# A change to a kernel

A Trainium2 kernel in raw Bass. Each change is traced through the code before it is run; then its result is given, and at the end why.

## The inputs

From the reference program:

~~~python
kernel_name = 'mk_macaron_d1_jaxref_r8_b7d470'
_drawn_inputs = setup_inputs
def setup_inputs(seed: int=0):
    np.random.seed(seed)
    _w = jnp.asarray
    def _L0_attn_setup():
        import jax, jax.numpy as jnp
        import numpy as np
        B, T, C = (4, 512, 128)
        H = 16
        D = C // H
        W_SCALE = 0.02
        key = jax.random.key(seed)
        ks = jax.random.split(key, 9)
        inp = {'x': jax.random.normal(ks[0], (B, T, C), dtype=jnp.float32)}
        for i, nm in enumerate(['q', 'k', 'v', 'o']):
            inp[f'W{nm}'] = jax.random.normal(ks[1 + i], (C, C), dtype=jnp.float32) * W_SCALE
            inp[f'b{nm}'] = jnp.zeros((C,), dtype=jnp.float32)
        return inp
    _L0_attn_in = _L0_attn_setup()
    def _L0_ffn_setup():
        import jax, jax.numpy as jnp
        import numpy as np
        E = 8
        K = 2
        CAP_FACTOR = 1.0
        key = jax.random.key(seed)
        k0, k1, k2, k3 = jax.random.split(key, 4)
        B, S, M, H = (4, 256, 128, 512)
        x = jax.random.normal(k0, (B, S, M), jnp.float32)
        wg = jax.random.normal(k1, (M, E), jnp.float32) * 0.02
        w1 = jax.random.normal(k2, (E, M, H), jnp.float32) * 0.02
        b1 = jnp.zeros((E, H), jnp.float32)
        w2 = jax.random.normal(k3, (E, H, M), jnp.float32) * 0.02
        b2 = jnp.zeros((E, M), jnp.float32)
        return {'x': x, 'wg': wg, 'w1': w1, 'b1': b1, 'w2': w2, 'b2': b2}
    _L0_ffn_in = _L0_ffn_setup()
    _d = {'L0_attn_x': _L0_attn_in['x'], 'L0_attn_Wq': _L0_attn_in['Wq'], 'L0_attn_bq': _L0_attn_in['bq'], 'L0_attn_Wk': _L0_attn_in['Wk'], 'L0_attn_bk': _L0_attn_in['bk'], 'L0_attn_Wv': _L0_attn_in['Wv'], 'L0_attn_bv': _L0_attn_in['bv'], 'L0_attn_Wo': _L0_attn_in['Wo'], 'L0_attn_bo': _L0_attn_in['bo'], 'L0_ffn_wg': _L0_ffn_in['wg'], 'L0_ffn_w1': _L0_ffn_in['w1'], 'L0_ffn_b1': _L0_ffn_in['b1'], 'L0_ffn_w2': _L0_ffn_in['w2'], 'L0_ffn_b2': _L0_ffn_in['b2']}
    _x0 = _d['L0_attn_x']
    _d['L0_attn_x'] = jax.random.normal(jax.random.fold_in(jax.random.key(seed), 1), (8, 512, 128), dtype=_x0.dtype)
    del _x0
    return _d
def setup_inputs(seed=0):
    import zlib
    import numpy as np
    out = dict(_drawn_inputs(seed))
    spreads = {'L0_attn_bq': (0.0, 2.0),
     'L0_attn_bk': (0.0, 2.0),
     'L0_attn_bv': (0.0, 0.369),
     'L0_attn_bo': (0.0, 0.1),
     'L0_ffn_b1': (0.0, 0.381),
     'L0_ffn_b2': (0.0, 0.1)}
    factors = {'L0_attn_Wq': 37.826, 'L0_attn_Wk': 23.844, 'L0_attn_Wv': 8.0}
    for name, (base, spread) in spreads.items():
        noise = np.random.default_rng([zlib.crc32(name.encode()), seed]).standard_normal(out[name].shape)
        drawn = base * np.exp(spread * noise) if base else spread * noise
        out[name] = jnp.asarray(drawn.astype(out[name].dtype))
    for name, factor in factors.items():
        out[name] = (out[name] * factor).astype(out[name].dtype)
    return out
~~~

## The kernel

This version passes the check below. Parts that the changes do not touch are left out, as marked.

~~~python
import concourse.bass as bass
from concourse import mybir
from contextlib import ExitStack
F32 = mybir.dt.float32
F32R = mybir.dt.float32r
BF16 = mybir.dt.bfloat16
I32 = mybir.dt.int32
ALU = mybir.AluOpType
ACT = mybir.ActivationFunctionType
AX = mybir.AxisListType.X
P = 128
NB, SEQ, C = 8, 512, 128
N = NB * SEQ
NT = N // P
GT = SEQ // P
NG = NT // GT
E, K, H = 8, 2, 512
HC = H // P
CAP = K * N // E
NCH = CAP // P
NSB = E * CAP // 512
HEADS, HD = 16, 8
EPS = 1e-5
FAR = -3e38
RSQRT_SEED = 1597463007.0
class Chain:
    def __init__(self, eng, sem):
        self.eng, self.sem, self.n, self.turns = eng, sem, 0, 0
    def add(self, ins):
        ins.then_inc(self.sem, 1)
        self.n += 1
    def wait(self):
        self.eng.wait_ge(self.sem, self.turns + self.n)
    def then(self, ins):
        self.add(ins)
        self.wait()
    def enter(self, i, count):
        self.start, self.count, self.turns = self.n, count, i * count
    def leave(self, turns):
        assert self.n - self.start == self.count, (self.n - self.start, self.count)
        self.n, self.turns = self.start + turns * self.count, 0
def macaron(nc, x_in, Wq, bq, Wk, bk, Wv, bv, Wo, bo, wg, w1, b1, w2, b2, out):
    ctx = ExitStack()
    with ctx:
        def sb(name, shape, dt=F32):
            return ctx.enter_context(nc.sbuf_tensor(name, shape, dt))
        def scoped(stage, name, shape, dt=F32):
            return stage.enter_context(nc.sbuf_tensor(name, shape, dt))
        def sem(name):
            return ctx.enter_context(nc.semaphore(name))
        def sems(name, n):
            return [sem(f"{name}{i}") for i in range(n)]
        xf = x_in.rearrange("b s c -> (b s) c")
        of = out.rearrange("b s c -> (b s) c")
        xn_dram = nc.dram_tensor("xn_dram", (N, C), F32, kind="Internal").ap()
        y_dram = nc.dram_tensor("y_dram", (E * CAP, C), F32, kind="Internal").ap()
        def rows(dram, at, tiles=GT):
            return dram[bass.ds(at, tiles * P), :].rearrange("(t p) c -> p t c", p=P)
        ident = sb("ident", [P, P])
        tri = sb("tri", [P, P], BF16)
        ones_bf = sb("ones_bf", [P, P], BF16)
        iota_lo = sb("iota_lo", [P, P])
        prefer = sb("prefer", [P, E])
        iota_hi = sb("iota_hi", [P, NCH])
        expert_base = sb("expert_base", [P, E])
        token_id = sb("token_id", [P, NT])
        carry = sb("carry", [P, E, K * NT])
        head_mask = sb("head_mask", [P, HEADS])
        block_mask = sb("block_mask", [P, P])
        ones_row = sb("ones_row", [2, P])
        ones2 = sb("ones2", [2, P], F32R)
        part01 = sb("part01", [2, 2])
        wg_sb = sb("wg_sb", [P, E])
        WT = sb("WT", [P, 4, C])
        bcol = sb("bcol", [P, E * HC + E + 1])
        nbq = sb("nbq", [P, 1])
        brow = sb("brow", [2, 3, C])
        bhi = sb("bhi", [2, 3, C], F32R)
        blo = sb("blo", [2, 3, C], F32R)
        bsum = sb("bsum", [2, 3, C])
        bpair = sb("bpair", [2, 3, C], F32R)
        wres = sb("wres", [P, E, 4, H], F32R)
        wst = [sb(f"wst{i}", [P, 4, H], F32R) for i in range(2)]
        x_sb = sb("x_sb", [P, NT, C])
        stats = sb("stats", [P, NT, 6])
        mean = sb("mean", [P, NT])
        nw = sb("nw", [P, 5, NT])
        rstd = sb("rstd", [P, NT])
        nmr = sb("nmr", [P, NT])
        gate = sb("gate", [P, K, NT])
        slot = sb("slot", [P, K, NT], I32)
        gidx = sb("gidx", [P, E * NCH], I32)
        bank = [ctx.enter_context(nc.psum_tensor(f"bank{i}", [P, 512], F32)) for i in range(8)]
        consts = sem("consts")
        const_chain = sem("const_chain")
        small_in = sems("small_in", 3)
        x_arrived = sems("x_arrived", 2)
        stats_done = sems("stats_done", 2)
        exp_raw_in = sems("exp_raw_in", 2)
        exp_hi = sem("exp_hi")
        exp_lo = sem("exp_lo")
        WT_ps = sem("WT_ps")
        WT_sb = sem("WT_sb")
        bpair_done = sem("bpair_done")
        dve_step = sem("dve_step")
        act_step = sem("act_step")
        rstd_done = sem("rstd_done")
        norm_dve = sem("norm_dve")
        norm_act = sem("norm_act")
        turned = sems("turned", 2)
        xnT_out = sems("xnT_out", 2)
        logits_done = sems("logits_done", 2)
        xn_stored = sems("xn_stored", 2)
        gap_done = sem("gap_done")
        exp_gap = sem("exp_gap")
        onehot_done = sem("onehot_done")
        counts_done = sem("counts_done")
        lo_ready = sem("lo_ready")
        lo_used = sem("lo_used")
        inverse_done = sem("inverse_done")
        gathered = sems("gathered", 4)
        w_loaded = sems("w_loaded", 2)
        xT_ready = sem("xT_ready")
        xh_ready = sem("xh_ready")
        xl_ready = sem("xl_ready")
        h_ready = sems("h_ready", HC)
        hf_ready = sems("hf_ready", HC)
        hh_ready = sems("hh_ready", HC)
        hl_ready = sems("hl_ready", HC)
        up_done = sem("up_done")
        yT_ready = sem("yT_ready")
        ytr_ready = sem("ytr_ready")
        y_ready = sem("y_ready")
# ... lines 134 to 149 left out
            ch.then(dve.tensor_scalar(y.bitcast(I32), v.bitcast(I32), -0.5, RSQRT_SEED, ALU.mult, ALU.add))
            for turn in range(3):
                ch.then(dve.tensor_tensor(a, y, y, ALU.mult))
                ch.then(dve.tensor_tensor(a, a, half, ALU.mult))
                ch.then(dve.scalar_tensor_tensor(out_ap if turn == 2 else y, a, 1.5, y, ALU.add, ALU.mult))
            ch.then(dve.scalar_tensor_tensor(nmr_ap, mean_ap, -1.0, out_ap, ALU.mult, ALU.mult))
        NBIAS = E * HC + E + 1
        class Route:
            def __init__(self, f, stage):
                self.f = f
                new = lambda name, shape, dt=F32: scoped(stage, f"{name}_{f}", shape, dt)
                self.L = new("logits", [P, NT, E])
                self.w = new("ranked", [P, NT, E])
                self.m = new("first", [P, NT])
                self.m2 = new("second", [P, NT])
                self.top = new("top", [P, NT])
                self.gap = new("gap", [P, NT])
                self.e2 = new("exp_gap_sb", [P, NT])
                self.choice = new("choice", [P, E, K, NT], BF16)
                self.pos = new("pos", [P, E, K * NT])
                self.cum = new("cum", [P, E, K * NT])
                self.base = new("base", [P, K * NT])
                self.at = new("at", [P, K * NT])
                self.at_i = new("at_i", [P, K * NT], I32)
                self.valid = new("valid", [P, K * NT])
                self.slotf = new("slotf", [P, K * NT])
                self.lof = new("lof", [P, K * NT])
                self.hif = new("hif", [P, K * NT])
                self.hi_oh = new("hi_oh", [P, K * NT, NCH])
                self.hi_tok = new("hi_tok", [P, K * NT, E * NCH], F32R)
                self.lo = new("lo", [P, 8, P], F32R)
                self.xns = new("xns", [P, 2, GT, C])
                self.xnT = new("xnT", [P, 2, SEQ])
            def sync(self, sp):
                f = self.f
                with sp.Fori(0, NG // 2) as i:
                    for u in range(2):
                        g = 2 * i + u
                        sp.wait_ge(norm_dve, NG * f + g + 1)
                        sp.wait_ge(norm_act, NG * f + g + 1)
                        sp.dma_start(rows(xn_dram, g * SEQ), self.xns[:, u]).then_inc(xn_stored[u], 16)
                for e in range(2):
                    if f == 0:
                        sp.wait_ge(exp_lo, e + 1)
                    sp.dma_start(wst[e][:].bitcast(F32), wres[:, e].bitcast(F32)).then_inc(w_loaded[e], 16)
                for u in range(2):
                    sp.wait_ge(xn_stored[u], 16 * NG // 2 * (f + 1))
                    sp.wait_ge(w_loaded[u], 16 * (E // 2 * f + 1))
            def scalar(self, act):
                f = self.f
                act.wait_ge(rstd_done, f + 1)
                with act.Fori(0, NG // 2) as i:
                    for u in range(2):
                        g = 2 * i + u
                        act.wait_ge(xn_stored[u], 16 * (NG // 2 * f + i))
                        act.wait_ge(turned[u], NG // 2 * f + i)
                        act.wait_ge(rstd_done, f + 1)
                        t = GT * g + GT - 1
                        nc.scalar.activation(self.xns[:, u, GT - 1], x_sb[:, bass.ds(t, 1), :].rearrange("p a c -> p (a c)"), ACT.Identity,
                                             bias=nmr[:, bass.ds(t, 1)], scale=rstd[:, bass.ds(t, 1)]).then_inc(norm_act, 1)
                    for u in range(2):
                        act.wait_ge(turned[u], NG // 2 * f + i + 1)
                        act.wait_ge(logits_done[u], NG // 2 * f + i)
                        nc.scalar.copy(self.xnT[:, u], bank[u][:]).then_inc(xnT_out[u], 1)
                act.wait_ge(gap_done, f + 1)
                nc.scalar.activation(self.e2[:], self.gap[:], ACT.Exp).then_inc(exp_gap, 1)
            def tensor(self, pe):
                f = self.f
                with pe.Fori(0, NG // 2) as i:
                    for u in range(2):
                        g = 2 * i + u
                        pe.wait_ge(norm_dve, NG * f + g + 1)
                        pe.wait_ge(norm_act, NG * f + g + 1)
                        pe.wait_ge(xnT_out[u], NG // 2 * f + i)
                        for t in range(GT):
                            last = nc.tensor.transpose(bank[u][:, t * P:(t + 1) * P], self.xns[:, u, t], ident[:])
                        last.then_inc(turned[u], 1)
                    for u in range(2):
                        g = 2 * i + u
                        pe.wait_ge(xnT_out[u], NG // 2 * f + i + 1)
                        for t in range(GT):
                            last = nc.tensor.matmul(bank[2][:, bass.ds((GT * g + t) * E, E)], self.xnT[:, u, t * P:(t + 1) * P],
                                                    wg_sb[:], start=True, stop=True)
                        last.then_inc(logits_done[u], 1)
                pe.wait_ge(onehot_done, f + 1)
                flat = self.choice[:].rearrange("p e k t -> p (e k t)")
                nc.tensor.matmul(bank[3][:], tri[:], flat, start=True, stop=True)
                nc.tensor.matmul(bank[4][:], ones_bf[:], flat, start=True, stop=True).then_inc(counts_done, 1)
                for j in range(K * NT):
                    pe.wait_ge(lo_ready, K * NT * f + j + 1)
                    nc.tensor.matmul(bank[5][:, 0:E * NCH], self.lo[:, j % 8], self.hi_tok[:, j],
                                     start=(j == 0), stop=(j == K * NT - 1)).then_inc(lo_used, 1)
            def vector(self, dve, ch):
                f = self.f
                layer_norm_scalars(ch, dve, stats, mean[:], rstd[:], nmr[:], [nw[:, q] for q in range(4)])
                dve.tensor_copy(nw[:, 4, 0:1], nmr[:, 0:1]).then_inc(rstd_done, 1)
                with dve.Fori(0, NG // 2) as i:
                    for u in range(2):
                        g = 2 * i + u
                        dve.wait_ge(xn_stored[u], 16 * (NG // 2 * f + i))
                        dve.wait_ge(turned[u], NG // 2 * f + i)
                        for tt in range(GT - 1):
                            t = GT * g + tt
                            last = dve.tensor_scalar(self.xns[:, u, tt], x_sb[:, bass.ds(t, 1), :].rearrange("p a c -> p (a c)"),
                                                     mean[:, bass.ds(t, 1)], rstd[:, bass.ds(t, 1)], ALU.subtract, ALU.mult)
                        last.then_inc(norm_dve, 1)
                for u in range(2):
# ... lines 257 to 311 left out
                gf = lambda k: gate[:, k]
                ch.then(dve.tensor_scalar(self.top[:], e2[:], 1.0, None, ALU.add))
                ch.then(dve.reciprocal(gap[:], self.top[:]))
                vk = lambda k: self.valid[:, k * NT:(k + 1) * NT]
                ch.add(dve.scalar_tensor_tensor(gf(0), gap[:], 0.5, vk(0), ALU.mult, ALU.mult))
                ch.then(dve.tensor_tensor(e2[:], e2[:], gap[:], ALU.mult))
                ch.then(dve.scalar_tensor_tensor(gf(1), e2[:], 0.5, vk(1), ALU.mult, ALU.mult))
                dve.wait_ge(lo_used, K * NT * (f + 1))
                ch.then(dve.tensor_copy(gidx[:], bank[5][:, 0:E * NCH]))
        class Experts:
            def __init__(self, f, stage):
                self.f, self.b = f, NSB * f
                new = lambda name, shape, dt=F32: scoped(stage, f"{name}_{f}", shape, dt)
                self.xg = new("xg", [P, 4, GT, C])
                self.xh = new("xh", [P, 2, 512], F32R)
                self.xl = new("xl", [P, 2, 512], F32R)
                self.hf = new("hf", [P, HC, 512])
                self.hh = new("hh", [P, 2, HC, 512], F32R)
                self.hl = new("hl", [P, 2, HC, 512], F32R)
                self.yT = new("yT", [P, 512])
                self.y_sb = new("y_sb", [P, 2, GT, C])
            def schedule(self, eng, step, warm=2):
                step(0, 0)
                step(0, 1)
                with eng.Fori(0, 3) as i:
                    for r in range(2, 6):
                        step(i, r)
                for r in range(2, 6):
                    step(3, r)
            @staticmethod
            def has(i, r, d):
                if isinstance(i, int):
                    return 0 <= 4 * i + r - d < NSB
                return True
            def sync(self, sp):
                def step(i, r):
                    s = 4 * i + r
                    if self.has(i, r, 2):
                        sp.wait_ge(y_ready, self.b + s - 1)
                        sp.dma_start(rows(y_dram, (s - 2) * 512), self.y_sb[:, r % 2]).then_inc(y_stored[r % 2], 16)
                    if r % 2 == 0 and not (isinstance(i, int) and (s < 2 or s + 2 >= NSB)):
                        slot_ = (r // 2 + 1) % 2
                        sp.wait_ge(hl_free, self.b + s)
                        sp.dma_start(wst[slot_][:].bitcast(F32), wres[:, bass.ds(2 * i + r // 2 + 1, 1)].rearrange("p a w n -> p (a w) n").bitcast(F32)).then_inc(w_loaded[slot_], 16)
                self.schedule(sp, step)
                for u in range(2):
                    sp.wait_ge(y_stored[u], 16 * NSB // 2 * (self.f + 1))
            def gpsimd(self, gp):
                for s in range(NSB):
                    S = self.b + s
                    if S >= 4:
                        gp.wait_ge(xT_ready, S - 3)
                    for t in range(GT):
                        j = GT * s + t
                        gp.indirect_dma_start(out=self.xg[:, s % 4, t], out_offset=None, in_=xn_dram,
                                              in_offset=bass.IndirectOffsetOnAxis(ap=gidx[:, j:j + 1], axis=0)).then_inc(gathered[s % 4], 16)
            def tensor(self, pe):
                f, b = self.f, self.b
                def turn(i, r):
                    pe.wait_ge(gathered[r % 4], 64 * (4 * f + i + r // 4 + 1))
                    pe.wait_ge(xl_ready, b + 4 * i + r)
                    for t in range(GT):
                        last = nc.tensor.transpose(bank[0][:, t * P:(t + 1) * P], self.xg[:, r % 4, t], ident[:])
                    last.then_inc(xT_ready, 1)
                def up(i, r, c):
                    w = wst[(r // 2) % 2]
                    s = 4 * i + r
                    if c == 0:
                        pe.wait_ge(xl_ready, b + s + 1)
                        pe.wait_ge(w_loaded[(r // 2) % 2], 16 * (4 * f + i + r // 4 + 1))
                    pe.wait_ge(hf_ready[c], b + s)
                    at = slice(c * P, (c + 1) * P)
                    nc.tensor.matmul(bank[1 + c][:], w[:, 0, at], self.xh[:, r % 2], start=True, stop=False)
                    nc.tensor.matmul(bank[1 + c][:], w[:, 0, at], self.xl[:, r % 2], start=False, stop=False)
                    nc.tensor.matmul(bank[1 + c][:], w[:, 2, at], self.xh[:, r % 2], start=False, stop=True).then_inc(h_ready[c], 1)
                def down(i, r, c):
                    w = wst[(r // 2) % 2]
                    s = 4 * i + r
                    pe.wait_ge(hl_ready[c], b + s + 1)
                    if c == 0:
                        pe.wait_ge(yT_ready, b + s)
                    at = slice(c * P, (c + 1) * P)
                    nc.tensor.matmul(bank[5][:], w[:, 1, at], self.hh[:, r % 2, c], start=(c == 0), stop=False)
                    nc.tensor.matmul(bank[5][:], w[:, 1, at], self.hl[:, r % 2, c], start=False, stop=False)
                    last = nc.tensor.matmul(bank[5][:], w[:, 3, at], self.hh[:, r % 2, c], start=False, stop=(c == HC - 1))
                    if c == HC - 1:
                        last.then_inc(hl_free, 1)
                def back(i, r):
                    s = 4 * i + r
                    pe.wait_ge(yT_ready, b + s + 1)
                    pe.wait_ge(y_ready, b + s)
                    for t in range(GT):
                        last = nc.tensor.transpose(bank[6][:, t * P:(t + 1) * P], self.yT[:, t * P:(t + 1) * P], ident[:])
                    last.then_inc(ytr_ready, 1)
                def step(i, r):
                    for c in range(HC):
                        if self.has(i, r, 0):
                            up(i, r, c)
                        if c == 0 and self.has(i, r, 2):
                            back(i, r - 2)
                        if self.has(i, r, 1):
                            down(i, r - 1, c)
                        if c == 0 and self.has(i, r, -1):
                            turn(i, r + 1)
                turn(0, 0)
                self.schedule(pe, step)
            def scalar(self, act):
                f, b = self.f, self.b
                def high(i, r):
                    act.wait_ge(xT_ready, b + 4 * i + r + 1)
                    nc.scalar.copy(self.xh[:, r % 2], bank[0][:]).then_inc(xh_ready, 1)
                def step(i, r):
                    s = 4 * i + r
                    if self.has(i, r, 2):
                        act.wait_ge(hl_free, b + s - 1)
                        act.wait_ge(ytr_ready, b + s - 2)
                        e = 2 * i + (r - 2) // 2
                        act.wait_ge(WT_sb, 2)
                        nc.scalar.activation(self.yT[:], bank[5][:], ACT.Identity,
                                             bias=bcol[:, bass.ds(E * HC + e, 1)]).then_inc(yT_ready, 1)
                    for c in range(HC):
                        if self.has(i, r, 0):
                            act.wait_ge(h_ready[c], b + s + 1)
                            act.wait_ge(hl_ready[c], b + s)
                            e = 2 * i + r // 2
                            bias = bcol[:, bass.ds(HC * e + c, 1)]
                            act.wait_ge(WT_sb, 2)
                            one = nc.scalar.activation(self.hf[:, c], bank[1 + c][:], ACT.Relu, bias=bias)
                            if c == HC - 1:
                                one = nc.scalar.activation(self.hh[:, r % 2, c], bank[1 + c][:], ACT.Relu, bias=bias)
                            one.then_inc(hf_ready[c], 1)
                        if c == 0 and self.has(i, r, -1):
                            high(i, r + 1)
                high(0, 0)
                self.schedule(act, step)
            def vector(self, dve):
                f, b = self.f, self.b
                def low(i, r):
                    dve.wait_ge(xh_ready, b + 4 * i + r + 1)
                    dve.tensor_tensor(self.xl[:, r % 2], bank[0][:], self.xh[:, r % 2].bitcast(F32), ALU.subtract).then_inc(xl_ready, 1)
                def step(i, r):
                    s = 4 * i + r
                    here = self.has(i, r, 0)
                    def h_high(c):
                        dve.wait_ge(hf_ready[c], b + s + 1)
                        dve.tensor_copy(self.hh[:, r % 2, c], self.hf[:, c]).then_inc(hh_ready[c], 1)
                    def h_low(c):
                        if c < HC - 1:
                            dve.wait_ge(hh_ready[c], b + s + 1)
                        else:
                            dve.wait_ge(hf_ready[c], b + s + 1)
                        dve.tensor_tensor(self.hl[:, r % 2, c], self.hf[:, c], self.hh[:, r % 2, c].bitcast(F32), ALU.subtract).then_inc(hl_ready[c], 1)
                    if here:
                        h_high(0)
                    if self.has(i, r, 2):
                        u = r % 2
                        dve.wait_ge(ytr_ready, b + s - 1)
                        dve.wait_ge(y_stored[u], 16 * (8 * f + 2 * i + (r - 2) // 2))
                        dve.tensor_copy(self.y_sb[:, u].rearrange("p t c -> p (t c)"), bank[6][:]).then_inc(y_ready, 1)
                    if here:
                        h_low(0)
                    if self.has(i, r, -1):
                        low(i, r + 1)
                    if here:
                        h_high(1)
                        h_high(2) if False else None
                        h_low(1)
                        h_high(2)
                        h_low(2)
                        h_low(3)
                low(0, 0)
# ... lines 483 to 504 left out
        class Attention:
# ... lines 506 to 526 left out
            def gather(self, gp):
                f = self.f
                for n in range(NG):
                    u = n % 2
                    if f * NG + n >= 2:
                        gp.wait_ge(yg_used[u], (NG * f + n) // 2)
                    for k in range(K):
                        for t in range(GT):
                            gp.indirect_dma_start(out=self.yg[:, u, k, t], out_offset=None, in_=y_dram,
                                                  in_offset=bass.IndirectOffsetOnAxis(ap=slot[:, k, GT * n + t:GT * n + t + 1], axis=0)).then_inc(yg_in[u], 16)
            def tensor(self, pe):
                def turn(u, n, i):
                    pe.wait_ge(a_norm, n + 1)
                    pe.wait_ge(a_anT, n)
                    for t in range(GT):
                        last = nc.tensor.transpose(bank[0][:, t * P:(t + 1) * P], self.an[:, u, t], ident[:])
                    last.then_inc(a_turned, 1)
# ... lines 544 to 556 left out
                def keysum(u, n, i):
                    pe.wait_ge(a_kk, n + 1)
                    pe.wait_ge(ones_col, 1)
                    pe.wait_ge(a_vact, n + 1)
                    pe.wait_ge(a_kvs, n)
                    for t in range(GT):
                        last = nc.tensor.matmul(bank[4][:, 0:C + 1], self.kk[:, u, t], self.vv[:, u, t], start=(t == 0), stop=(t == GT - 1))
                    last.then_inc(a_kv, 1)
                def query(u, n, i):
                    pe.wait_ge(a_kvs, n + 1)
                    pe.wait_ge(a_qT, n + 1)
                    pe.wait_ge(a_at, n)
                    for t in range(GT):
                        at = slice(t * P, (t + 1) * P)
                        nc.tensor.matmul(bank[5][:, at], self.qT[:, u, at], self.kv[:, u, 0:C], start=True, stop=True)
                        last = nc.tensor.matmul(bank[6][:, t * HEADS:(t + 1) * HEADS], self.qT[:, u, at],
                                                self.kv[:, u, C:C + HEADS], start=True, stop=True)
                    last.then_inc(a_num, 1)
                def turn_out(u, n, i):
                    pe.wait_ge(a_at, n + 1)
                    pe.wait_ge(a_atT, n)
                    for t in range(GT):
                        last = nc.tensor.transpose(bank[7][:, t * P:(t + 1) * P], self.an[:, u, t], ident[:])
                    last.then_inc(a_att, 1)
                def project(u, n, i):
                    pe.wait_ge(a_atT, n + 1)
                    pe.wait_ge(a_x2, n)
                    pe.wait_ge(a_qact, 2 * i + 2)
                    for t in range(GT):
                        at = slice(t * P, (t + 1) * P)
                        nc.tensor.matmul(bank[1][:, at], self.atT[:, u, at], WT[:, 3], start=True, stop=False)
                        last = nc.tensor.matmul(bank[1][:, at], ones2[:], bpair[:, 2], start=False, stop=True)
                    last.then_inc(a_o, 1)
# ... lines 590 to 593 left out
            def scalar(self, act, ch):
                def norm(u, n, i):
                    act.wait_ge(a_x1, i + 1)
                    for t in range(GT):
                        q = GT * u + t
                        last = nc.scalar.activation(self.an[:, u, t], self.x1[:, u, t], ACT.Identity,
                                                    bias=self.rsa[:, 1, q:q + 1], scale=self.rsa[:, 0, q:q + 1])
                    last.then_inc(a_norm, 1)
                def anT_out(u, n, i):
                    act.wait_ge(a_turned, n + 1)
                    nc.scalar.copy(self.anT[:, u], bank[0][:]).then_inc(a_anT, 1)
                def q_act(u, n, i):
                    act.wait_ge(a_q, n + 1)
                    bias = bcol[:, NBIAS - 1:NBIAS]
                    ch.add(nc.scalar.activation(self.ex[:, u], bank[1][:], ACT.Relu, bias=nbq[:], scale=-1.0))
                    nc.scalar.activation(self.re_[:, u], bank[1][:], ACT.Relu, bias=bias)
                    ch.wait()
                    nc.scalar.activation(self.ex[:, u], self.ex[:, u], ACT.Exp, scale=-1.0).then_inc(a_qact, 1)
                def k_act(u, n, i):
                    act.wait_ge(a_k, n + 1)
                    act.wait_ge(a_qT, n + 1)
                    ch.add(nc.scalar.activation(self.ex[:, u], bank[2][:], ACT.Relu, scale=-1.0))
                    nc.scalar.activation(self.re_[:, u], bank[2][:], ACT.Relu)
                    ch.wait()
                    nc.scalar.activation(self.ex[:, u], self.ex[:, u], ACT.Exp, scale=-1.0).then_inc(a_kact, 1)
                    nc.scalar.copy(self.vv[:, u, :, 0:C], bank[3][:].rearrange("p (t c) -> p t c", c=C)).then_inc(a_vact, 1)
                def atT_out(u, n, i):
                    act.wait_ge(a_att, n + 1)
                    nc.scalar.copy(self.atT[:, u], bank[7][:]).then_inc(a_atT, 1)
                with act.Fori(0, NG // 2) as i:
                    ch.enter(i, 4)
                    for part in (norm, anT_out, q_act, k_act, atT_out):
                        for u in range(2):
                            part(u, 2 * i + u, i)
                ch.leave(NG // 2)
            def front(self, dve, ch, i):
                for u in range(2):
                    n = 2 * i + u
                    dve.wait_ge(yg_in[u], 128 * (i + 1))
                    for t in range(GT):
                        tt = GT * n + t
                        xt = x_sb[:, bass.ds(tt, 1), :].rearrange("p a c -> p (a c)")
                        ch.add(dve.scalar_tensor_tensor(self.x1[:, u, t], self.yg[:, u, 0, t], gate[:, 0, bass.ds(tt, 1)], xt, ALU.mult, ALU.add))
                    ch.wait()
                    for t in range(GT):
                        tt = GT * n + t
                        ch.add(dve.scalar_tensor_tensor(self.x1[:, u, t], self.yg[:, u, 1, t], gate[:, 1, bass.ds(tt, 1)], self.x1[:, u, t], ALU.mult, ALU.add))
                    dve.tensor_copy(self.nwa[:, 4, 0:1], self.yg[:, u, 1, GT - 1, 0:1]).then_inc(yg_used[u], 1)
                ch.wait()
# ... lines 643 to 648 left out
            FRONT = 16 + 8 + 7 + 3 + 9 + 1
            def vector(self, dve, ch):
                def q_sum(u, n, i):
                    dve.wait_ge(a_qact, n + 1)
                    dve.tensor_tensor(self.qT[:, u], self.ex[:, u], self.re_[:, u], ALU.add).then_inc(a_qT, 1)
                def k_sum(u, n, i):
                    dve.wait_ge(a_kact, n + 1)
                    dve.tensor_tensor(self.kk[:, u].rearrange("p t c -> p (t c)"), self.ex[:, u], self.re_[:, u], ALU.add).then_inc(a_kk, 1)
                def kv_mask(u, n, i):
                    dve.wait_ge(a_kv, n + 1)
                    ch.add(dve.tensor_tensor(self.kv[:, u, 0:C], bank[4][:, 0:C], block_mask[:], ALU.mult))
                    ch.add(dve.tensor_tensor(self.kv[:, u, C:C + HEADS], head_mask[:], bank[4][:, C:C + 1].to_broadcast([P, HEADS]), ALU.mult))
                    ch.wait()
                    dve.tensor_copy(self.nwa[:, 4, 1:2], self.kv[:, u, 0:1]).then_inc(a_kvs, 1)
                def divide(u, n, i):
                    dve.wait_ge(a_num, n + 1)
                    ch.then(dve.tensor_scalar(self.den[:, u], bank[6][:, 0:GT * HEADS].rearrange("p (t h) -> p t h", h=HEADS), 1e-6, None, ALU.max))
                    ch.then(dve.reciprocal(self.den[:, u], self.den[:, u]))
                    dve.tensor_tensor(self.an[:, u].rearrange("p t (h d) -> p (t h) d", d=HD), bank[5][:].rearrange("p (a d) -> p a d", d=HD),
                                      self.den[:, u].rearrange("p t h -> p (t h)").unsqueeze(2).to_broadcast([P, GT * HEADS, HD]), ALU.mult).then_inc(a_at, 1)
                def residual(u, n, i):
                    dve.wait_ge(a_o, n + 1)
                    ch.add(dve.tensor_tensor(x_sb[:, bass.ds(GT * n, GT), :], bank[1][:].rearrange("p (t c) -> p t c", c=C), self.x1[:, u], ALU.add))
                    ch.wait()
                    dve.tensor_copy(self.nwa[:, 4, 2:3], self.x1[:, u, 0, 0:1]).then_inc(a_x2, 1)
                    for t in range(GT):
                        at = bass.ds(GT * n + t, 1)
                        ch.add(dve.bn_stats(stats[:, at].rearrange("p a s -> p (a s)"), x_sb[:, at].rearrange("p a c -> p (a c)")))
                with dve.Fori(0, NG // 2) as i:
# ... lines 678 to 685 left out
        def dve_chain(dve):
            if chain[0] is None:
                chain[0] = Chain(dve, dve_step)
            chain[0].eng = dve
            return chain[0]
        with ExitStack() as stage, nc.Block() as block:
            route = Route(0, stage)
            wexp_raw = scoped(stage, "wexp_raw", [P, 2, 2, H])
            wraw = scoped(stage, "wraw", [P, 4, C])
            brows = scoped(stage, "brows", [NBIAS, P])
            @block.sync
            def _(sp):
                with sp.Fori(0, NG // 2) as i:
                    for u in range(2):
                        sp.wait_ge(x_arrived[u], 16 * i)
                        sp.dma_start(x_sb[:, bass.ds((2 * i + u) * GT, GT), :], rows(xf, (2 * i + u) * SEQ)).then_inc(x_arrived[u], 16)
                with sp.Fori(0, E // 2) as i:
                    for u in range(2):
                        e = 2 * i + u
                        sp.wait_ge(exp_lo, 2 * i)
                        sp.dma_start(wexp_raw[:, u, 0], w1[bass.ds(e, 1)].rearrange("a m h -> m (a h)")).then_inc(exp_raw_in[u], 16)
                        sp.dma_start(wexp_raw[:, u, 1].rearrange("p (c m) -> p c m", m=C),
                                     w2[bass.ds(e, 1)].rearrange("a (c p) m -> p (a c) m", p=P)).then_inc(exp_raw_in[u], 16)
                route.sync(sp)
            @block.gpsimd
            def _(gp):
                ch = Chain(gp, const_chain)
                ch.add(nc.gpsimd.memset(ident[:], 0.0))
                ch.add(nc.gpsimd.memset(tri[:], 1.0))
                ch.add(nc.gpsimd.memset(head_mask[:], 1.0))
                ch.add(nc.gpsimd.memset(ones_row[:], 1.0))
                ch.add(nc.gpsimd.memset(part01[:], 0.0))
                ch.add(nc.gpsimd.memset(ones_bf[:], 1.0))
                ch.then(nc.gpsimd.memset(carry[:], 1.0))
                fl = dict(allow_small_or_imprecise_dtypes=True)
                ch.add(nc.gpsimd.affine_select(out=ident[:], in_=ident[:], compare_op=ALU.not_equal, fill=1.0, base=0, pattern=[[-1, P]], channel_multiplier=1))
                ch.add(nc.gpsimd.affine_select(out=tri[:], in_=tri[:], compare_op=ALU.is_ge, fill=0.0, base=0, pattern=[[1, P]], channel_multiplier=-1))
                ch.add(nc.gpsimd.affine_select(out=part01[:], in_=part01[:], compare_op=ALU.not_equal, fill=1.0, base=0, pattern=[[-1, 2]], channel_multiplier=1))
                ch.add(nc.gpsimd.memset(carry[:, :, 0:1], 0.0))
                ch.then(nc.gpsimd.affine_select(out=head_mask[:], in_=head_mask[:], compare_op=ALU.is_ge, fill=0.0, base=0, pattern=[[-HD, HEADS]], channel_multiplier=1))
                ch.then(nc.gpsimd.affine_select(out=head_mask[:], in_=head_mask[:], compare_op=ALU.is_ge, fill=0.0, base=HD - 1, pattern=[[HD, HEADS]], channel_multiplier=-1))
                ch.add(nc.gpsimd.tensor_copy(block_mask[:].rearrange("p (h d) -> p h d", d=HD), head_mask[:].unsqueeze(2).to_broadcast([P, HEADS, HD])))
                ch.add(nc.gpsimd.iota(iota_lo[:], pattern=[[1, P]], base=0, channel_multiplier=0, **fl))
                ch.add(nc.gpsimd.iota(prefer[:], pattern=[[-1, E]], base=E, channel_multiplier=0, **fl))
                ch.add(nc.gpsimd.iota(iota_hi[:], pattern=[[P, NCH]], base=0, channel_multiplier=0, **fl))
                ch.add(nc.gpsimd.iota(expert_base[:], pattern=[[CAP, E]], base=0, channel_multiplier=0, **fl))
                ch.then(nc.gpsimd.iota(token_id[:], pattern=[[P, NT]], base=0, channel_multiplier=1, **fl))
                nc.gpsimd.tensor_copy(ones2[:], ones_row[:]).then_inc(consts, 1)
                with gp.Fori(0, E // 2) as i:
                    for u in range(2):
                        gp.wait_ge(exp_hi, 2 * i + u + 1)
                        w = wres[:, bass.ds(2 * i + u, 1)].rearrange("p a w n -> p (a w) n")
                        nc.gpsimd.tensor_tensor(w[:, 2:4], wexp_raw[:, u], w[:, 0:2].bitcast(F32), ALU.subtract).then_inc(exp_lo, 1)
            @block.scalar
            def _(act):
                for j, W in enumerate((Wq, Wk, Wv, Wo)):
                    act.dma_start(wraw[:, j], W).then_inc(small_in[0], 16)
                act.dma_start(wg_sb[:], wg).then_inc(small_in[2], 16)
                act.dma_start(brows[0:E * HC], b1.rearrange("e (c p) -> (e c) p", p=P)).then_inc(small_in[1], 16)
                act.dma_start(brows[E * HC:E * HC + E], b2).then_inc(small_in[1], 16)
                act.dma_start(brows[NBIAS - 1:NBIAS], bq.rearrange("(a n) -> a n", a=1)).then_inc(small_in[1], 16)
                for j, bias in enumerate((bk, bv, bo)):
                    for row in range(2):
                        act.dma_start(brow[row:row + 1, j], bias.rearrange("(a n) -> a n", a=1)).then_inc(small_in[1], 16)
                act.wait_ge(WT_ps, 1)
                nc.scalar.copy(WT[:].rearrange("p w c -> p (w c)"), bank[6][:]).then_inc(WT_sb, 1)
                nc.scalar.copy(bcol[:], bank[7][:, 0:NBIAS])
                nc.scalar.mul(nbq[:], bank[7][:, NBIAS - 1:NBIAS], -1.0).then_inc(WT_sb, 1)
                with act.Fori(0, E // 2) as i:
                    for u in range(2):
                        act.wait_ge(exp_raw_in[u], 32 * (i + 1))
                        w = wres[:, bass.ds(2 * i + u, 1)].rearrange("p a w n -> p (a w) n")
                        nc.scalar.copy(w[:, 0:2], wexp_raw[:, u]).then_inc(exp_hi, 1)
                route.scalar(act)
            @block.tensor
            def _(pe):
                pe.wait_ge(consts, 1)
                pe.wait_ge(small_in[0], 64)
                for j in range(4):
                    nc.tensor.transpose(bank[6][:, j * P:(j + 1) * P], wraw[:, j], ident[:])
                pe.wait_ge(small_in[1], 16 * 9)
                nc.tensor.transpose(bank[7][:, 0:NBIAS], brows[:], ident[0:NBIAS, 0:NBIAS]).then_inc(WT_ps, 1)
                pe.wait_ge(small_in[2], 16)
                route.tensor(pe)
            @block.vector
            def _(dve):
                ch = dve_chain(dve)
                with dve.Fori(0, NG // 2) as i:
                    ch.enter(i, 2 * GT)
                    for u in range(2):
                        g = 2 * i + u
                        dve.wait_ge(x_arrived[u], 16 * (i + 1))
                        for t in range(GT):
                            at = bass.ds(GT * g + t, 1)
                            ch.add(dve.bn_stats(stats[:, at].rearrange("p a s -> p (a s)"), x_sb[:, at].rearrange("p a c -> p (a c)")))
                ch.leave(NG // 2)
                ch.wait()
                dve.wait_ge(consts, 1)
                dve.wait_ge(small_in[1], 16 * 9)
                ch.then(dve.tensor_copy(bhi[:], brow[:]))
                ch.add(dve.tensor_tensor(blo[:], brow[:], bhi[:].bitcast(F32), ALU.subtract))
                ch.then(dve.tensor_scalar(bsum[:], bhi[:].bitcast(F32), part01[:, 0:1], None, ALU.mult))
                ch.then(dve.scalar_tensor_tensor(bpair[:], blo[:].bitcast(F32), part01[:, 1:2], bsum[:], ALU.mult, ALU.add))
                route.vector(dve, ch)
        def experts_block(f):
            with ExitStack() as stage, nc.Block() as block:
                experts = Experts(f, stage)
                @block.sync
                def _(sp):
                    experts.sync(sp)
                @block.gpsimd
                def _(gp):
                    experts.gpsimd(gp)
                @block.tensor
                def _(pe):
                    experts.tensor(pe)
                @block.scalar
                def _(act):
                    experts.scalar(act)
                @block.vector
                def _(dve):
                    experts.vector(dve)
# ... lines 808 to 811 left out
            def _(gp):
                nc.gpsimd.memset(attention.vv[:, :, :, C:C + 1], 1.0).then_inc(ones_col, 1)
                attention.gather(gp)
            @block.tensor
            def _(pe):
                attention.tensor(pe)
            @block.scalar
            def _(act):
                attention.scalar(act, Chain(act, act_step))
            @block.vector
            def _(dve):
                attention.vector(dve, dve_chain(dve))
# ... lines 824 to 826 left out
            def _(sp):
                route.sync(sp)
            @block.scalar
            def _(act):
                route.scalar(act)
            @block.tensor
            def _(pe):
                route.tensor(pe)
            @block.vector
            def _(dve):
                route.vector(dve, dve_chain(dve))
        experts_block(1)
        with ExitStack() as stage, nc.Block() as block:
            last_sum = Attention(stage, 1)
            @block.gpsimd
            def _(gp):
                last_sum.gather(gp)
            @block.vector
            def _(dve):
                ch = dve_chain(dve)
                with dve.Fori(0, NG // 2) as i:
                    ch.enter(i, 2 * GT)
                    for u in range(2):
# ... lines 850 to 852 left out
                        for t in range(GT):
                            tt = GT * n + t
                            xt = x_sb[:, bass.ds(tt, 1), :].rearrange("p a c -> p (a c)")
                            ch.add(dve.scalar_tensor_tensor(last_sum.x1[:, u, t], last_sum.yg[:, u, 0, t], gate[:, 0, bass.ds(tt, 1)], xt, ALU.mult, ALU.add))
                        ch.wait()
                        for t in range(GT):
                            tt = GT * n + t
                            last = dve.scalar_tensor_tensor(last_sum.x1[:, u, t], last_sum.yg[:, u, 1, t], gate[:, 1, bass.ds(tt, 1)], last_sum.x1[:, u, t], ALU.mult, ALU.add)
                        last.then_inc(yg_used[u], 1)
                ch.leave(NG // 2)
            @block.sync
            def _(sp):
                with sp.Fori(0, NG // 2) as i:
                    for u in range(2):
                        sp.wait_ge(yg_used[u], NG // 2 + i + 1)
                        sp.dma_start(rows(of, (2 * i + u) * SEQ), last_sum.x1[:, u]).then_inc(out_stored[u], 16)
                for u in range(2):
                    sp.wait_ge(out_stored[u], 16 * NG // 2)
_INS = ["L0_attn_x", "L0_attn_Wq", "L0_attn_bq", "L0_attn_Wk", "L0_attn_bk", "L0_attn_Wv", "L0_attn_bv", "L0_attn_Wo",
        "L0_attn_bo", "L0_ffn_wg", "L0_ffn_w1", "L0_ffn_b1", "L0_ffn_w2", "L0_ffn_b2"]
_OUTS = [((8, 512, 128), "float32")]
def kernel(**inputs):
# ... lines 875 to 880 left out
    for name in _INS:
        a = _np.ascontiguousarray(inputs[name])
        arrays[f"in_{name}"] = a
        args.append(nc.dram_tensor(f"in_{name}", a.shape, _mybir.dt.from_np(a.dtype), kind="ExternalInput").ap())
    for i, (shape, dtype) in enumerate(_OUTS):
        args.append(nc.dram_tensor(f"out_{i}", shape, _mybir.dt.from_np(_np.dtype(dtype)), kind="ExternalOutput").ap())
# ... lines 887 to 890 left out
~~~

## The check

Each version is built for the chip and then run in the instruction-level simulator with its race detector on. The run must end, and the outputs must be finite and agree with the reference within bounds. A version can fail by a data race, a semaphore race, a deadlock, NaN or inf, wrong values, a read of memory that it has not written, or a refusal by the build. The simulator fills memory that was never written with NaN and refuses most reads of bytes that still belong to an earlier tile.

## Change 1, to the kernel above

~~~diff
--- before.py
+++ after.py
@@ -72,7 +72,7 @@
         part01 = sb("part01", [2, 2])
         wg_sb = sb("wg_sb", [P, E])
         WT = sb("WT", [P, 4, C])
-        bcol = sb("bcol", [P, E * HC + E + 1])
+        bcol = sb("bcol", [P, E * (HC + 1) + 1])
         nbq = sb("nbq", [P, 1])
         brow = sb("brow", [2, 3, C])
         bhi = sb("bhi", [2, 3, C], F32R)
@@ -80,6 +80,7 @@
         bsum = sb("bsum", [2, 3, C])
         bpair = sb("bpair", [2, 3, C], F32R)
         wres = sb("wres", [P, E, 4, H], F32R)
+        bst = [sb(f"bst{i}", [P, HC + 1]) for i in range(2)]
         wst = [sb(f"wst{i}", [P, 4, H], F32R) for i in range(2)]
         x_sb = sb("x_sb", [P, NT, C])
         stats = sb("stats", [P, NT, 6])
@@ -191,10 +192,13 @@
                 for e in range(2):
                     if f == 0:
                         sp.wait_ge(exp_lo, e + 1)
-                    sp.dma_start(wst[e][:].bitcast(F32), wres[:, e].bitcast(F32)).then_inc(w_loaded[e], 16)
+                        sp.dma_start(wst[e][:].bitcast(F32), wres[:, e].bitcast(F32)).then_inc(w_loaded[e], 16)
+                    if f == 0:
+                        sp.wait_ge(WT_sb, 2)
+                    sp.dma_start(bst[e][:], bcol[:, e * (HC + 1):(e + 1) * (HC + 1)]).then_inc(w_loaded[e], 16)
                 for u in range(2):
                     sp.wait_ge(xn_stored[u], 16 * NG // 2 * (f + 1))
-                    sp.wait_ge(w_loaded[u], 16 * (E // 2 * f + 1))
+                    sp.wait_ge(w_loaded[u], 32 * (E // 2 * f + 1))
             def scalar(self, act):
                 f = self.f
                 act.wait_ge(rstd_done, f + 1)
@@ -203,7 +207,6 @@
                         g = 2 * i + u
                         act.wait_ge(xn_stored[u], 16 * (NG // 2 * f + i))
                         act.wait_ge(turned[u], NG // 2 * f + i)
-                        act.wait_ge(rstd_done, f + 1)
                         t = GT * g + GT - 1
                         nc.scalar.activation(self.xns[:, u, GT - 1], x_sb[:, bass.ds(t, 1), :].rearrange("p a c -> p (a c)"), ACT.Identity,
                                              bias=nmr[:, bass.ds(t, 1)], scale=rstd[:, bass.ds(t, 1)]).then_inc(norm_act, 1)
@@ -353,6 +356,8 @@
                         slot_ = (r // 2 + 1) % 2
                         sp.wait_ge(hl_free, self.b + s)
                         sp.dma_start(wst[slot_][:].bitcast(F32), wres[:, bass.ds(2 * i + r // 2 + 1, 1)].rearrange("p a w n -> p (a w) n").bitcast(F32)).then_inc(w_loaded[slot_], 16)
+                        sp.wait_ge(yT_ready, self.b + s)
+                        sp.dma_start(bst[slot_][:], bcol[:, bass.ds((2 * i + r // 2 + 1) * (HC + 1), HC + 1)]).then_inc(w_loaded[slot_], 16)
                 self.schedule(sp, step)
                 for u in range(2):
                     sp.wait_ge(y_stored[u], 16 * NSB // 2 * (self.f + 1))
@@ -378,7 +383,7 @@
                     s = 4 * i + r
                     if c == 0:
                         pe.wait_ge(xl_ready, b + s + 1)
-                        pe.wait_ge(w_loaded[(r // 2) % 2], 16 * (4 * f + i + r // 4 + 1))
+                        pe.wait_ge(w_loaded[(r // 2) % 2], 32 * (4 * f + i + r // 4 + 1))
                     pe.wait_ge(hf_ready[c], b + s)
                     at = slice(c * P, (c + 1) * P)
                     nc.tensor.matmul(bank[1 + c][:], w[:, 0, at], self.xh[:, r % 2], start=True, stop=False)
@@ -425,17 +430,13 @@
                     if self.has(i, r, 2):
                         act.wait_ge(hl_free, b + s - 1)
                         act.wait_ge(ytr_ready, b + s - 2)
-                        e = 2 * i + (r - 2) // 2
-                        act.wait_ge(WT_sb, 2)
                         nc.scalar.activation(self.yT[:], bank[5][:], ACT.Identity,
-                                             bias=bcol[:, bass.ds(E * HC + e, 1)]).then_inc(yT_ready, 1)
+                                             bias=bst[(r // 2 + 1) % 2][:, HC:HC + 1]).then_inc(yT_ready, 1)
                     for c in range(HC):
                         if self.has(i, r, 0):
                             act.wait_ge(h_ready[c], b + s + 1)
                             act.wait_ge(hl_ready[c], b + s)
-                            e = 2 * i + r // 2
-                            bias = bcol[:, bass.ds(HC * e + c, 1)]
-                            act.wait_ge(WT_sb, 2)
+                            bias = bst[(r // 2) % 2][:, c:c + 1]
                             one = nc.scalar.activation(self.hf[:, c], bank[1 + c][:], ACT.Relu, bias=bias)
                             if c == HC - 1:
                                 one = nc.scalar.activation(self.hh[:, r % 2, c], bank[1 + c][:], ACT.Relu, bias=bias)
@@ -749,7 +750,10 @@
                         act.dma_start(brow[row:row + 1, j], bias.rearrange("(a n) -> a n", a=1)).then_inc(small_in[1], 16)
                 act.wait_ge(WT_ps, 1)
                 nc.scalar.copy(WT[:].rearrange("p w c -> p (w c)"), bank[6][:]).then_inc(WT_sb, 1)
-                nc.scalar.copy(bcol[:], bank[7][:, 0:NBIAS])
+                by_expert = bcol[:, 0:E * (HC + 1)].rearrange("p (e c) -> p e c", c=HC + 1)
+                nc.scalar.copy(by_expert[:, :, 0:HC], bank[7][:, 0:E * HC].rearrange("p (e c) -> p e c", c=HC))
+                nc.scalar.copy(by_expert[:, :, HC], bank[7][:, E * HC:E * HC + E])
+                nc.scalar.copy(bcol[:, NBIAS - 1:NBIAS], bank[7][:, NBIAS - 1:NBIAS])
                 nc.scalar.mul(nbq[:], bank[7][:, NBIAS - 1:NBIAS], -1.0).then_inc(WT_sb, 1)
                 with act.Fori(0, E // 2) as i:
                     for u in range(2):
~~~

### Trace

1. Hunks in order.
   - `bcol` is respelled `[P, E * (HC + 1) + 1]`.
   - New `bst` holds two `[P, 5]` F32 tiles.
   - `Route.sync` moves the `wst[e]` load under `if f == 0`, adds a `WT_sb` wait and a `bst[e]` load on `w_loaded[e]`, and changes the final wait from 16 to 32 times its count.
   - `Route.scalar` drops the inner `rstd_done` wait.
   - `Experts.sync` adds a `yT_ready` wait and a `bst[slot_]` load on `w_loaded[slot_]`.
   - `Experts.tensor` waits for 32 times its count.
   - `Experts.scalar` takes both biases from `bst` and drops the `WT_sb` waits.
   - The setup on the scalar queue fills `bcol` grouped by expert, reading `bank[7]`.

2. Shape of `bcol`. With E = 8 and HC = 4, the old width is 32 + 8 + 1 = 41 and the new one is 8·5 + 1 = 41. `NBIAS` is still 41. `by_expert` covers columns 0 to 39, with expert e at 5e..5e+4. The first copy moves 32 columns, e-major and c-minor, matching `brows` rows `(e c)`. The second puts b2 columns 32..39 at 5e+4. The third fills column 40, which `q_act` reads as `NBIAS - 1`. All 41 columns are written, from PSUM by ScalarE in F32, which is legal. The two `bst` tiles add 40 bytes per partition before padding, so growth is small.

3. Does the SP read of `bcol` follow its writers? The three copies carry no increment; the following `nc.scalar.mul(nbq...)` raises `WT_sb` to 2. The Trainium skill's PSUM page describes the ScalarE queue as strict FIFO and engine-attached updates as firing on completion. `sp.wait_ge(WT_sb, 2)` for f == 0 therefore stands behind them. That wait forms no cycle: the scalar program reaches `mul` after `WT_ps`, before its `exp_hi` loop. For f = 1 the block order follows.

4. Removed `rstd_done` wait. `Route.scalar` still opens with `act.wait_ge(rstd_done, f + 1)` before the Fori, and `rstd`/`nmr` do not change inside it. This one closes.

5. Which expert does each `bst` read name? For relu at s = 4i + r the expert is 2i + r//2, whose parity is (r//2) % 2. For i = 0, r = 0 that is slot 0, expert 0; r = 4 is slot 0, expert 2. For yT at r the block is s−2, expert 2i + r//2 − 1, with parity (r//2 + 1) % 2. At r = 2 that is slot 0, expert 0, and at r = 5 slot 1, expert 1. Both match.

6. Can a `bst` load overwrite a bias still needed? At i = 0, r = 2, s = 2, the load brings expert 2 into slot 0, which held expert 0 for blocks 0 and 1. `sp.wait_ge(yT_ready, self.b + s)` needs two yT results, blocks 0 and 1. Their relus are earlier on the ScalarE FIFO, and yT of block 1 also waits `hl_free`, which follows `hl_ready` for that block. A middle trip, i = 1, r = 4, s = 8: expert 5 goes to slot 1, formerly expert 3, blocks 6 and 7; yT count 8 covers block 7. The overwrite is ordered.

7. Does that new wait block SP in a cycle? yT of block s−1 is issued in the scalar program's step s+1, after `hl_free` s and `ytr_ready` s−1. Those come from the tensor program's step s, whose weights were loaded at SP's step s−2 or before. The y copy of block s−2 needs only the store of block s−4, issued at SP step s−2. Nothing there needs the load being held, first used at step s+2.

8. Does the relu wait for the `bst` data? `act.wait_ge(h_ready[c], b + s + 1)` follows the tensor program's c = 0 wait on 32·(4f + i + r//4 + 1). Two DMAs share that semaphore, and the DMA page warns that an intermediate value says nothing. The wait asks for the full sum of both, and the next pair is not issued until that use has finished, so no foreign increment can fill it.

9. Count `w_loaded[0]` for the first layer. `Route.sync` with f = 0 gives 16 for `wst` and 16 for `bst`: 32. Its final wait is 32·(0 + 1) = 32, met. In `Experts.sync`, CAP = 1024 and NSB = 16. The static steps (0,0) and (0,1) load nothing. The Fori over i = 0, 1, 2 loads at r = 2 into slot 0 (experts 2, 4, 6) and at r = 4 into slot 1 (experts 3, 5, 7). Step (3,2) has s = 14, where s + 2 >= 16, and (3,4) has s = 16; both skip. Each slot gains 3·32 = 96, making 128. The tensor waits of this layer run 32, 64, 96, 128: all met.

10. Count it for the second layer. The moved `sp.dma_start(wst[e]...)` now stands inside `if f == 0:`, so with f = 1 only the `bst[e]` load remains:
   - the increment per slot is 16, giving 128 + 16 = 144;
   - the last line of the routine is `sp.wait_ge(w_loaded[u], 32 * (E // 2 * f + 1))`, which is 32·5 = 160.

   Does any other instruction add the missing 16? The printed increments of `w_loaded` are those in `Route.sync` and `Experts.sync`. The latter's second use, `experts_block(1)`, comes after this block. SP never passes 144 against 160.

11. Could the second route be built with f = 0? Its construction is in left-out lines 824 to 826. The names scoped by f, and `experts_block(1)` directly after it, point to f = 1. The old wait, 16·5 = 80, agreed with 16 + 48 + 16 for f = 1, so the constant confirms that the dropped load was part of the count.

12. A second consequence lies behind the hang: after layer one `wst[0]` and `wst[1]` hold experts 6 and 7, so layer two's first blocks would use the wrong weights. Execution does not reach them.

13. Weighing. The bias layout, slot parity, overwrite order and first-layer counts hold. The certain fault on every schedule is SP waiting in the second `Route.sync` for 160 on a semaphore that stops at 144. No data race or bad value was found ahead of it. The forecast is a hang at the end of the second routing block.

Verdict before the run: it deadlocks (chance of passing: 3 in 100).

### Result

The version deadlocked.

~~~text
DeadlockException: Deadlock detected!
simulate(): machine quiescent with 5 timeline(s) still parked — deadlock:
  Core 0: SP waits for an instruction of its own.
  The program has branches, so an instruction said to be still to come may never run.
  Core 0: SP is stuck at I-3049 (EventSemaphore, just after kernel.py:198): w_loaded0 (Sem140) is 144 and must be >= 160. SP I-3760 (DMACopy, kernel.py:358) would add 16, but comes 12 instructions after this wait, on the same engine; 1 more instruction would add to it.
  Core 0: PL is stuck at I-3725 (EventSemaphore): barrier_Pool_Activation_PE_DVE_SP_gather (Sem96) is 3 and must be >= 4. SP I-3722 (Drain) would add 1, but comes 2 instructions after I-3049, where SP is stuck; 8 more instructions would add to it.
  Core 0: PE is stuck at I-3719 (EventSemaphore, just before kernel.py:379): barrier_Pool_Activation_PE_DVE_SP_release (Sem97) is 0 and must be >= 1. PL I-3726 (EventSemaphore, just before kernel.py:371) would add 4, but comes 1 instruction after I-3725, where PL is stuck; 2 more instructions would add to it.
  Core 0: ACT is stuck at I-3717 (EventSemaphore, just before kernel.py:427): barrier_Pool_Activation_PE_DVE_SP_release (Sem97) is 0 and must be >= 1. PL I-3726 (EventSemaphore, just before kernel.py:371) would add 4, but comes 1 instruction after I-3725, where PL is stuck; 2 more instructions would add to it.
  ... the rest is left out
~~~

## Trying a fix

Step 10 found this fault: `SP` is stuck in the second `Route.sync` with `w_loaded0` at 144 against 160. The `wst[e]` load, indented under `if f == 0:`, is missing there. A repair must issue it in both layers, which also cures step 12; lowering the awaited count would leave the wrong weights.

~~~diff
--- before.py
+++ after.py
@@ -193,5 +193,5 @@
                     if f == 0:
                         sp.wait_ge(exp_lo, e + 1)
-                        sp.dma_start(wst[e][:].bitcast(F32), wres[:, e].bitcast(F32)).then_inc(w_loaded[e], 16)
+                    sp.dma_start(wst[e][:].bitcast(F32), wres[:, e].bitcast(F32)).then_inc(w_loaded[e], 16)
                     if f == 0:
                         sp.wait_ge(WT_sb, 2)
~~~

Each slot then gains 32 in the second route, so 128 becomes 160 and the wait is met; the second layer's tensor waits run 160, 192, 224, 256. The load restores experts 0 and 1 after the first experts block has ended, so no earlier reader is overtaken. The remaining risk is a second-layer fault that the hang hid, chiefly in the `bst` reloads, but their ordering matches the first layer's, which ran through. Chance of passing: 93 in 100.

The patched version passed the check.

The run confirms that the load in both layers ends the hang and that the second layer's `bst` reloads pass; the patched version was not run on a chip. The patch cures the fault, since the missing load itself returns. It adds no wait and takes back only the move of the `wst[e]` load under the condition: the `bst` tiles, the grouped `bcol` and the dropped waits all stay. The single hunk was the whole patch, so the run tested it alone.

## Why change 1 failed

The deciding rule is the code's own arithmetic: a wait for at least a count passes only if the instructions that can run before it supply that count, in every layer. Before the change, the `wst[e]` load stood outside the condition and ran in both routing blocks, which kept the count whole and refilled `wst` for the second layer. A chip would be harmed too: the Trainium skill's page on hangs lists unsatisfiable semaphore waits as a cause.

The trace in hindsight. Step 10 decided it. One slip: step 7 says the y copy of block s−2 "needs only the store of block s−4". The code also has `dve.wait_ge(ytr_ready, b + s - 1)`, the transpose of block s−2. No cycle follows from that, as that transpose is issued in the tensor program's step s. Step 11 rested on left-out lines for f = 1; the printed 160 settles it, since f = 0 would ask 32. The second fault in step 12, stale experts 6 and 7, is real in the failing code but never reached. The patched version does not have it. That version also keeps the `bst` layout, slot choice and `yT_ready` wait closed in steps 2 to 8, and it passed the simulator.

To carry over. When a change puts one of several loads on a shared semaphore under a layer condition and rescales its waits, add up the increments for every layer, and check that each staging buffer is refilled before that layer uses it.
